# A change to a kernel

A Trainium2 kernel in raw Bass. Each change is traced through the code before it is run; then its result is given, and at the end why.

## The inputs

From the reference program:

~~~python
kernel_name = 'mk_gnn_resnorm_d4_gnn_r32_a80f78'
~~~

The reference program's inputs, by name, type and shape:

~~~text
x: float32 [3125, 128]
src: int32 [100000]
dst: int32 [100000]
edge_attr_64: float32 [100000, 64]
edge_weight: float32 [100000]
node_type_100: int32 [3125]
L0_gnn_Ws: float32 [5, 128, 128]
L0_gnn_bs: float32 [5, 128]
L1_gnn_W1: float32 [128, 128]
L1_gnn_as1: float32 [4, 32]
L1_gnn_ad1: float32 [4, 32]
L1_gnn_b1: float32 [128]
L1_gnn_W2: float32 [128, 128]
L1_gnn_as2: float32 [4, 32]
L1_gnn_ad2: float32 [4, 32]
L1_gnn_b2: float32 [128]
L1_gnn_W3: float32 [128, 128]
L1_gnn_as3: float32 [1, 128]
L1_gnn_ad3: float32 [1, 128]
L1_gnn_b3: float32 [128]
L2_gnn_emb: float32 [100, 128]
L2_gnn_Wd: float32 [64, 128]
L2_gnn_bd: float32 [128]
L2_gnn_Wc: float32 [256, 128]
L2_gnn_bc: float32 [128]
L3_gnn_W1: float32 [128, 128]
L3_gnn_b1: float32 [128]
L3_gnn_W2: float32 [128, 128]
L3_gnn_b2: float32 [128]
~~~

## The kernel

This version passes the check below. Parts that the changes do not touch are left out, as marked.

~~~python
from contextlib import ExitStack
import numpy as np
import concourse.bass as bass
from concourse import mybir
P = 128
N, E, D = 3125, 100000, 128
NB = -(-N // P)
NP_ = NB * P
T = 784
EP = P * T
SLOTS = 4
CT = 14
CT0 = 7
NRBF = 64
SKIP = 1 << 20
BIG = 3.0e38
GB = 3
NG = -(-NB // GB)
# ... lines 19 to 21 left out
WD = 32
# ... lines 23 to 33 left out
GR = 512
NLIST = -(-NB // 2)
NGR = EP // GR + NLIST - 1
SEG = NGR // NLIST
NPOS = NGR * GR
SRC = 2 * P
LO = 2 * P
NHI = NPOS // LO
# ... lines 42 to 55 left out
assert all((EP * i + NLIST * i * (GR - 1)) // (NLIST * GR) <= SEG * i for i in range(1, NLIST + 1))
CSCALE = 2.0 ** 40
NDEN = -(-NP_ // 512)
SZ = CT * (D + 2 * HEADS)
# ... lines 60 to 63 left out
for k, ps in enumerate(PASSES):
# ... lines 65 to 69 left out
GAT1, GAT2, GAT3, CF, GCN1, GCN2 = 5, 6, 7, 8, 9, 10
NDENSE = 11
POST = [range(0, 4), range(4, 7), range(7, NG)]
# ... lines 73 to 79 stand in the diff
        def sb(name, shape, dt=fp32):
            return ctx.enter_context(nc.sbuf_tensor(name, shape, dt))
        def sem(name):
            return ctx.enter_context(nc.semaphore(name))
        def dram(name, shape, dt=fp32):
            return nc.dram_tensor(name, shape, dt, kind="Internal").ap()
        table = {w: dram(f"table{w}", (NP_, w)) for w in (2 * D, D + 2 * HEADS)}
        runs = {w: dram(f"runs{w}", (EP, w)) for w in (D, D + 2 * HEADS)}
        adj = dram("adj", (NP_, NP_))
        runs_cf = dram("runs_cf", (EP, D))
# ... lines 90 to 96 stand in the diff
        dst_f, keep01, keepM, gate = (edges[:, q * T:(q + 1) * T] for q in range(4))
        src_i = edges[:, 4 * T:].bitcast(i32)
        idx = [sb(f"idx{b}", [P, CT], i32) for b in range(SLOTS)]
        GS = sb("GS", [P, 2 * SLOTS * SZ])
        G_all = GS[:, 0:SLOTS * SZ]
        G = [G_all[:, b * SZ:(b + 1) * SZ] for b in range(SLOTS)]
        S_all = GS[:, SLOTS * SZ:]
        S = [S_all[:, b * SZ:(b + 1) * SZ] for b in range(SLOTS)]
# ... lines 105 to 107 left out
        Hx = sb("Hx", [P, NB * (D + 8)])
        dst_i = Hx[:, 0:T].bitcast(i32)
        xT = sb("xT", [P, NP_])
        aggT = sb("aggT", [P, NP_])
        AGG = aggT[:, :].rearrange("p (b d) -> p b d", d=D)
        EMB = R[:, 0:NB * D].rearrange("p (b d) -> p b d", d=D)
        ad_e = sb("ad_e", [P, 4, NP_ // 4])
        ident = sb("ident", [P, P])
# ... lines 116 to 120 left out
        w_raw = aggT[:, 3 * T:3 * T + NL0 * D].rearrange("p (l d) -> p l d", d=D)
# ... lines 122 to 128 left out
        aux = sb("aux", [P, 2 * CT0 * P + SLOTS * CT0 * NRBF])
        eaT_all = aux[:, 0:2 * CT0 * P]
        eaT = eaT_all[0:NRBF + 1, :].rearrange("p (h n) -> p h n", h=2)
        ea_all = aux[:, 2 * CT0 * P:]
# ... lines 133 to 141 left out
        key_hot = [Hx[:, t * (KEYS // 2):(t + 1) * (KEYS // 2)].bitcast(bf16) for t in range(GE)]
# ... lines 143 to 147 left out
        counts = aggT[:, :]
        stairs = GS[:, 4 * GE * P + 2 * GE * NSLOT:4 * GE * P + 2 * GE * NSLOT + 3 * NSLOT]
        steps = stairs[:, 2 * NSLOT:3 * NSLOT]
        rows_a = [GS[:, q * GE * P:(q + 1) * GE * P] for q in range(4)]
        item_t = [GS[:, 4 * GE * P + q * GE * NSLOT:4 * GE * P + (q + 1) * GE * NSLOT] for q in range(2)]
        H0 = T * NLIST
        T1 = 200
        place_flat = GS[:, 2 * SLOTS * SZ - H0:]
        place_sb = place_flat.rearrange("p (t s) -> p t s", s=NLIST)
        assert 2 * SLOTS * SZ - H0 >= 2 * SZ and 2 * SLOTS * SZ - H0 + T1 * NLIST >= SLOTS * SZ
        hsplit = GS[:, H0:H0 + NLIST * HW // 2].bitcast(bf16)
        hsplit4 = hsplit.rearrange("p (b q d) -> p b q d", q=SPLIT, d=D)
# ... lines 160 to 166 stand in the diff
        V_sb = [xT[:, 512 + b * GR:512 + (b + 1) * GR] for b in range(4)]
        best = [R[:, 0:NB * D], ad_flat[:, 0:NB * D]]
        end_idx = Hx[:, GE * KEYS // 2:GE * KEYS // 2 + NLIST * NB].bitcast(i32)
        grp_list = Hx[0:1, GE * KEYS // 2 + NLIST * NB:GE * KEYS // 2 + NLIST * NB + NGR].bitcast(i32)
        l_of, src1, dst1, ldst = (ad_flat[:, q * T:(q + 1) * T] for q in range(4))
        l_eq, l_pos, l_prev, l_last = (xT[:, q * T:(q + 1) * T] for q in range(4))
        pos_hi, pos_val, pos_at = (aggT[:, q * T:(q + 1) * T] for q in range(3))
        pos_act = aggT[:, T:3 * T].rearrange("p (q t) -> p q t", t=T)
        lists = X[:, :, :].rearrange("p b d -> p (b d)")[:, 2400:3200]
        kept = aggT[:, 3 * T + NL0 * D:3 * T + NL0 * D + 208]
# ... lines 177 to 182 left out
        hi_hot = [[ring[:, t * (NHI // 2):(t + 1) * (NHI // 2)].bitcast(fp16) for t in range(CT0)] for ring in (xflat, R)]
        lo_hot_s = [[ring[:, CT0 * NHI // 2 + t * (LO // 2):CT0 * NHI // 2 + (t + 1) * (LO // 2)].bitcast(fp16) for t in range(CT0)] for ring in (xflat, R)]
        lo_far = [xflat[:, 2400 + q * LO:2400 + (q + 1) * LO] for q in range(2)]
        sort_col = [R[:, 2400 + q * 2 * CT0:2400 + (q + 1) * 2 * CT0].rearrange("p (q t) -> p q t", t=CT0) for q in range(2)]
# ... lines 187 to 193 stand in the diff
        dst_row = [S_all[:, j * NP_:(j + 1) * NP_] for j in range(2)]
        pos_exp = [R[:, 0:NP_], xT[:, :]]
# ... lines 196 to 201 stand in the diff
        nodes = sb("nodes", [P, 16, NB])
        nodes_i = sb("nodes_i", [P, 3, NB], i32)
        edge_i = sb("edge_i", [P, 5], i32)
# ... lines 205 to 225 left out
        tmpg = GS[:, 2 * NP_ + 8 * NB * 4:2 * NP_ + 8 * NB * 4 + GB * D].rearrange("p (b d) -> p b d", d=D)
        tmp_h = [GS[:, 8192 + q * GB * D:8192 + (q + 1) * GB * D].rearrange("p (b d) -> p b d", d=D) for q in range(2)]
# ... lines 228 to 230 left out
        na = GS[:, 2 * NP_:2 * NP_ + 8 * NB * 4].rearrange("p (q n) -> p q n", q=8)
        PS = ctx.enter_context(nc.psum_tensor("PS", [P, 8, 512], fp32))
# ... lines 233 to 266 left out
        aggT_ps = sem("aggT_ps")
        aggT_sb = sem("aggT_sb")
# ... lines 269 to 295 left out
        cf_in = sem("cf_in")
        cf_ready = sem("cf_ready")
# ... lines 298 to 308 left out
        sort_ready = sem("sort_ready")
# ... lines 310 to 338 left out
        rows_ps = sem("rows_ps")
        rows_sb = sem("rows_sb")
        pair_exp = sem("pair_exp")
# ... lines 342 to 347 stand in the diff
        acc_T = sem("acc_T")
        acc_used = sem("acc_used")
        den_ps = sem("den_ps")
# ... lines 351 to 360 left out
        def blocks(g):
            return range(GB * g, min(NB, GB * g + GB))
        def span(g):
            return slice(blocks(g)[0], blocks(g)[-1] + 1)
# ... lines 365 to 372 left out
        def ps_rows(bank, g, w):
            return PS[:, bank, 0:w * len(blocks(g))].rearrange("p (b w) -> p b w", w=w)
        def psum_row():
            return PS[:, 0:7, :].rearrange("p k c -> p (k c)")[:, 0:NP_]
# ... lines 377 to 390 left out
        def adj_tile(q):
            slot = adj_slot(q)[0]
            return (G_all, S_all)[slot // 2][:, (slot % 2) * NP_:(slot % 2 + 1) * NP_]
# ... lines 394 to 404 left out
        def _(sp):
# ... lines 406 to 412 left out
            with nc.allow_non_contiguous_dma(reason="small vector, once"):
# ... lines 414 to 416 left out
            with nc.allow_non_contiguous_dma(reason="small vectors, once"):
# ... lines 418 to 443 left out
            def store_table(k, rw):
                for g in range(NG):
                    sp.wait_ge(h_sb, NG * k + g + 1)
                    sp.dma_start(node_rows(table[rw])[:, span(g), 0:WIDTH[k]], rows(Hx, WIDTH[k])[:, span(g), :]).then_inc(table_stored, 16)
# ... lines 448 to 458 left out
            def groups_io(z):
                def bring(q):
# ... lines 461 to 465 left out
                    sp.dma_start(keep8[:, at], srt_keep[g0 * GR:(g0 + 4) * GR].rearrange("(o e) -> o e", o=1).to_broadcast([P, 4 * GR])).then_inc(quad_in[h], 16)
                    if z == 0:
                        sp.dma_start(src8[:, at], srt_src[g0 * GR:(g0 + 4) * GR].rearrange("(o e) -> o e", o=1).to_broadcast([P, 4 * GR])).then_inc(quad_in[h], 16)
                    else:
                        sp.dma_start(hot8[:, 4 * h:4 * h + 4, :], hot_rows[g0:g0 + 4, :, :].rearrange("g p e -> p g e")).then_inc(quad_in[h], 16)
                def store_rows(i):
                    sp.wait_ge(group_sb, z * NGR + i + 1)
                    sp.dma_start(vrow[P + i * GR:P + (i + 1) * GR, :].rearrange("(p j) f -> p (j f)", j=4), T_sb[i % 4]).then_inc(row_stored[i % 4], 16)
                if z == 0:
                    sp.wait_ge(sort_ready, 1)
                    sp.dma_start(srt_src.rearrange("(p e) -> p e", p=QH), src_out).then_inc(sort_stored, 16)
                    sp.dma_start(srt_keep.rearrange("(p e) -> p e", p=QH), keep_out).then_inc(sort_stored, 16)
# ... lines 478 to 532 left out
            for g in range(NG):
                sp.wait_ge(end_in[g], 16 * len(blocks(g)) * NPASS)
            sp.wait_ge(item_stored, 16 * NSLOT)
            for q in range(4 * NB):
# ... lines 537 to 540 left out
                elif NB + 2 <= q < 2 * NB:
                    sp.wait_ge(pair_w, q - NB - 1)
                elif 2 * NB <= q < 2 * NB + SLOTS:
                    sp.wait_ge(pair_w, NB)
# ... lines 545 to 547 left out
            for g in range(NG):
# ... lines 549 to 551 left out
                if full:
                    sp.dma_start(out[a:a + full * P, :].rearrange("(b p) d -> p b d", p=P), X[:, blocks(g)[0]:blocks(g)[0] + full, :]).then_inc(out_stored, 16)
                    n_out += 1
                if n % P:
                    sp.dma_start(out[a + full * P:a + n, :], X[0:n % P, blocks(g)[0] + full, :]).then_inc(out_stored, 16)
# ... lines 557 to 559 left out
        def _(gp):
            count = 0
            def link(ins):
                nonlocal count
                count += 1
                ins.then_inc(chain_g, 1)
                gp.wait_ge(chain_g, count)
# ... lines 567 to 621 left out
            for k, ps in enumerate(PASSES):
# ... lines 623 to 629 left out
                if H:
                    gp.wait_ge(zero_stored, 32)
                    hv = rows(Hx, rw)
                    for b in range(NB):
                        if b % GB == 0:
                            gp.wait_ge(h_sb, NG * k + b // GB + 1)
# ... lines 636 to 689 left out
        def _(act):
# ... lines 691 to 697 left out
            def transposed(dst, ps_sem, sb_sem, g, n0):
                m = P * len(blocks(g))
                act.wait_ge(ps_sem, n0 + g + 1)
                if g == 0 and sb_sem is xT_sb and n0:
                    act.wait_ge(h_ps, n0)
                nc.scalar.copy(dst[:, GB * P * g:GB * P * g + m], PS[:, g % 2, 0:m]).then_inc(sb_sem, 1)
# ... lines 704 to 732 left out
            def item_keys(k, c):
# ... lines 734 to 739 left out
                for t in range(GE + 1):
                    if t < GE:
                        nc.scalar.activation(key_act[t], iota_n, ACT.Abs, bias=key_col[:, t:t + 1], scale=-1.0).then_inc(key_step, 1)
                    if t:
                        act.wait_ge(key_step, step + 1 + t)
                        nc.scalar.activation(key_act[t - 1], key_act[t - 1], ACT.Relu, bias=small[:, 31:32], scale=-CSCALE).then_inc(key_ready, 1)
# ... lines 746 to 765 left out
            def sort_lows(c, b):
# ... lines 767 to 772 left out
                for t in range(CT0 + 1):
                    if t < CT0:
# ... lines 775 to 778 left out
                        nc.scalar.activation(lo_far[t % 2], iota_n[:, 0:LO], ACT.Abs, bias=sort_col[q][:, 1, t:t + 1], scale=sort_col[q][:, 0, t:t + 1]).then_inc(key_step, 1)
# ... lines 780 to 786 left out
            for k, ps in enumerate(PASSES):
# ... lines 788 to 842 left out
                if kind == "gat":
# ... lines 844 to 849 left out
                    for q, groups in enumerate(POST):
                        act.wait_ge(post_arg, len(POST) * (k - GAT1) + q + 1)
                        cs = slice(span(groups[0]).start * H, span(groups[-1]).stop * H)
                        nc.scalar.activation(na[:, 4:6, cs], na[:, 2:4, cs], ACT.Exp).then_inc(post_exp, 1)
                        for g in groups:
                            layer_function(ACT.Relu, k, g)
# ... lines 856 to 863 stand in the diff
            act.wait_ge(rows_sb, 2)
            hx = rows(Hx, WIDTH[GAT3])
            for m in range(NB):
                if m >= 2:
# ... lines 868 to 873 stand in the diff
            act.wait_ge(pair_max, NB)
            nc.scalar.copy(den_rows, PS[0:NDEN, 7, :])
            nc.scalar.copy(xT[:, :], psum_row()).then_inc(acc_sb, 1)
# ... lines 877 to 890 left out
        def _(pe):
            pe.wait_ge(ready_const, 1)
            pe.wait_ge(part_ready, 1)
            nc.tensor.matmul(PS[:, 5, 0:P], small[:, 1:2].to_broadcast([P, P]), ident[:, :], start=True, stop=True)
            nc.tensor.matmul(PS[:, 5, P:P + 1], shift[:, :], small[:, 1:2], start=True, stop=True).then_inc(part_rows, 1)
            pe.wait_ge(part_ready, 2)
            nc.tensor.matmul(PS[:, 5, 2 * P:3 * P], small[:, 8:9].to_broadcast([P, P]), ident[:, :], start=True, stop=True).then_inc(part_rows, 1)
# ... lines 898 to 904 left out
            def dense(d):
                src, w = src_of(d), WIDTH[d]
                for g in range(NG):
# ... lines 908 to 911 left out
                    for n, b in enumerate(blocks(g)):
                        ins = nc.tensor.transpose(PS[:, g % 2, n * P:(n + 1) * P], src[:, b, :], ident[:, :])
# ... lines 914 to 917 left out
            def product(d, g):
# ... lines 919 to 922 left out
                for n, b in enumerate(blocks(g)):
                    o = PS[:, 2 + (NG * d + g) % 2, n * w:(n + 1) * w]
                    ins = nc.tensor.matmul(o, xT[:, b * P:(b + 1) * P], WR[:, d, 0:w], start=True, stop=(d != CF))
                    if d == CF:
                        ins = nc.tensor.matmul(o, aggT[:, b * P:(b + 1) * P], WR[:, NDENSE, 0:w], start=False, stop=True)
                ins.then_inc(h_ps, 1)
            weight(nc.tensor.transpose(PS[:, 4, 0:D], w_raw[:, 0, :], ident[:, :]))
            dense(0)
            for l in range(1, NL0):
                weight(nc.tensor.transpose(PS[:, 4, 0:D], w_raw[:, l, :], ident[:, :]))
            pe.wait_ge(att_ready, 1)
            for j, h in enumerate((HEADS, HEADS, 1)):
                weight(nc.tensor.transpose(PS[:, 4, 0:D], WR[:, GAT1 + j, 0:D], ident[:, :]))
# ... lines 936 to 939 left out
            for q in range(WPB):
                last_dst = WD * q + WD - 1
                ins = nc.tensor.matmul(PS[:, 5, q * NB:(q + 1) * NB], ident[:, last_dst:last_dst + 1].to_broadcast([P, P]), nd(N_CNT),
# ... lines 943 to 945 left out
            nc.tensor.matmul(PS[:, 7, 0:NLIST], small[:, 30:31].to_broadcast([P, P]), lists[:, 0:NLIST], start=True, stop=True)
            nc.tensor.matmul(PS[:, 7, 16:16 + NLIST], tri[:, :], lists[:, 0:NLIST], start=True, stop=True)
            nc.tensor.transpose(PS[0:NLIST, 7, 32:32 + P], lists[:, 16:16 + NLIST], ident[:, :]).then_inc(lists_ps, 1)
            pe.wait_ge(lists_step, LISTS_LAST)
            nc.tensor.transpose(PS[:, 7, 160:160 + NLIST], lists[0:NLIST, 200:200 + P], ident[0:NLIST, 0:NLIST]).then_inc(lists_ps, 1)
            pe.wait_ge(item_step, ITEMS_CHOSEN)
            nc.tensor.transpose(PS[0:NW - 1, 5, 0:P], win[:, 0, 0:NW - 1], ident[:, :]).then_inc(hi_ps, 1)
            pe.wait_ge(lists_step, LISTS_PLACED)
            pe.wait_ge(hi_taken, 1)
            def group_gather(z, i):
# ... lines 956 to 963 left out
                for m in range(2):
                    for q in range(SPLIT):
                        ins = nc.tensor.matmul(PS[:, i % 4, :], h_stage[i % 4][:, (m * SPLIT + q) * D:(m * SPLIT + q + 1) * D],
                                               hot[i % 8][:, m * GR:(m + 1) * GR],
# ... lines 968 to 1003 left out
            for k, ps in enumerate(PASSES):
# ... lines 1005 to 1013 left out
                if kind == "first":
                    pe.wait_ge(h_sb, NG)
                    def filters(i, first=False):
                        for b in range(SLOTS):
# ... lines 1018 to 1022 left out
                            for t in range(CT0):
                                ins = nc.tensor.transpose(PS[0:NRBF, t // 4, (t % 4) * P:(t % 4 + 1) * P],
                                                          ea[b][:, t * NRBF:(t + 1) * NRBF], ident[:, :])
# ... lines 1026 to 1035 left out
                    def sort_chunk(c, b, first=False, last=False):
                        for t in range(CT0):
                            pe.wait_ge(sort_hot, c * CT0 + t + 1)
                            pe.wait_ge(key_ready, c * CT0 + t + 1)
                            for j in range(2):
                                ins = nc.tensor.matmul(PS[:, 6 + j, 0:NHI], lo_hot_s[b % 2][t][:, j * P:(j + 1) * P], hi_hot[b % 2][t],
                                                       start=(first and t == 0), stop=(last and t == CT0 - 1), skip_group_check=True)
# ... lines 1043 to 1052 left out
                    sort_chunk(T // CT0 - 1, SLOTS - 1, last=True)
# ... lines 1054 to 1068 left out
                last = s_rows(SLOTS - 1, ps)[:, ps["CT"] - 1, :]
                ins = nc.tensor.transpose(PS[:, tail_bank(ps), 0:P], last[:, 0:D], ident[:, :])
                if kind == "first":
                    ins = nc.tensor.transpose(PS[:, 5, P:2 * P], s_cf(SLOTS - 1)[:, CT0 - 1, :], ident[:, :])
                if H:
                    nc.tensor.transpose(PS[0:H, 6, P:2 * P], last[:, D:D + H], ident[:, :])
                    ins = nc.tensor.transpose(PS[0:H, 6, 2 * P:3 * P], last[:, D + H:D + 2 * H], ident[:, :])
# ... lines 1076 to 1080 left out
                if kind == "first":
                    pe.wait_ge(sort_sb, 1)
                    for j in range(2):
                        for q in range(4):
                            c = (q % 2) * LO + j * P
                            ins = nc.tensor.transpose(PS[0:QH, 6 + q // 2, c:c + P],
                                                      sorted_sb[:, j * NHI:(j + 1) * NHI].rearrange("p (h q) -> p q h", q=4)[:, q, :], ident[:, :])
                    ins.then_inc(sort_T, 1)
                pe.wait_ge(tail_V, nth + 1)
                ins = nc.tensor.transpose(PS[:, tail_bank(ps), 0:P], V[:, 0:P], ident[:, :])
                if kind == "first":
                    ins = nc.tensor.transpose(PS[:, 5, P:2 * P], V2[:, 0:P], ident[:, :])
                if H:
                    nc.tensor.transpose(PS[:, 6, P:P + H], dV[0:H, 0:P], ident[0:H, 0:H])
                    ins = nc.tensor.transpose(PS[:, 6, 2 * P:2 * P + H], mV[0:H, 0:P], ident[0:H, 0:H])
                ins.then_inc(tail_C, 1)
                if kind == "first":
                    pe.wait_ge(item_step, ITEMS_FLOAT)
                    for q in range(2):
                        for t in range(GE):
                            for half, m in ((0, P), (1, NSLOT - P)):
                                c = t % 2 * NSLOT + half * P
                                nc.tensor.transpose(PS[:, 4 * q + t // 2, c:c + m],
                                                    rows_a[2 * q + half][0:m, t * P:(t + 1) * P], ident[0:m, 0:m])
                    nc.tensor.matmul(PS[:, 3, NSLOT:2 * NSLOT], small[0:NW - 1, 30:31].to_broadcast([NW - 1, P]), steps[0:NW - 1, :], start=True, stop=True).then_inc(item_ps, 1)
                    pe.wait_ge(item_step, ITEMS_TAKEN)
            dense(GAT3)
            pe.wait_ge(dense_step, DENSE_MIN)
# ... lines 1109 to 1122 stand in the diff
                    pe.wait_ge(max_used, g - 1)
                for n, b in enumerate(blocks(g)):
                    ins = nc.tensor.transpose(PS[:, g % 2, n * P:(n + 1) * P], big_max[:, b * P:(b + 1) * P], ident[:, :])
                ins.then_inc(max_T, 1)
            pe.wait_ge(dense_step, DENSE_ROWS)
            for j, q in enumerate((N_ROW1, N_ROW2)):
                if j:
                    pe.wait_ge(rows_sb, 1)
                for b in range(NB):
                    ins = nc.tensor.matmul(PS[:, b // 4, (b % 4) * P:(b % 4 + 1) * P], nodes[:, q, b:b + 1].to_broadcast([P, P]),
# ... lines 1133 to 1150 stand in the diff
            ins.then_inc(den_ps, 1)
            for g in range(NG):
                if g >= 2:
                    pe.wait_ge(acc_used, g - 1)
                for n, b in enumerate(blocks(g)):
                    ins = nc.tensor.transpose(PS[:, g % 2, n * P:(n + 1) * P], xT[:, b * P:(b + 1) * P], ident[:, :])
# ... lines 1157 to 1159 left out
            for r in range(2):
# ... lines 1161 to 1163 left out
                for m in range(NB):
                    q = (2 + r) * NB + m
                    adj_wait(pe, q)
                    for c in range(0, NP_, 512):
                        n = min(512, NP_ - c)
                        ins = nc.tensor.matmul(PS[:, c // 512, 0:n], rows(Hx, D)[:, m, :], adj_tile(q)[:, c:c + n],
# ... lines 1170 to 1174 left out
                for g in range(NG):
                    if g >= 2:
                        pe.wait_ge(gcn_out, r * NG + g - 1)
                    for n, b in enumerate(blocks(g)):
                        ins = nc.tensor.transpose(PS[:, g % 2, n * P:(n + 1) * P], xT[:, b * P:(b + 1) * P], ident[:, :])
# ... lines 1180 to 1182 left out
        def _(dve):
            vec = nc.vector
            count = 0
            def link(ins):
                nonlocal count
                count += 1
                ins.then_inc(chain_v, 1)
                dve.wait_ge(chain_v, count)
            def tt(o, a, b, op):
                return vec.tensor_tensor(o, a, b, op)
            def ts(o, a, s1, s2, op0, op1=None):
                return vec.tensor_scalar(o, a, s1, s2, op0, op1) if op1 is not None else vec.tensor_scalar(o, a, s1, None, op0)
            link(vec.memset(ad_e[:, :, :], 0.0))
            link(vec.memset(FX2[:, :], -BIG))
# ... lines 1197 to 1199 left out
            link(vec.memset(small[:, 30:31], 1.0))
            link(vec.memset(small[:, 31:32], CSCALE))
            link(vec.memset(keep_run[:, :], -BIG))
# ... lines 1203 to 1205 left out
            link(vec.memset(mV[:, 0:1], -BIG))
# ... lines 1207 to 1211 left out
            link(ts(small[:, 1:2], dst_f[:, T - 1:T], 1.0, None, ALU.add))
            ts(small[:, 2:3], dst_f[:, 0:1], 1.0, None, ALU.add).then_inc(part_ready, 1)
# ... lines 1214 to 1216 left out
            link(ts(keepM[:, :], keepM[:, :], BIG, None, ALU.mult))
# ... lines 1218 to 1220 left out
            link(vec.tensor_copy(small[:, 3:4], PS[:, 5, P:P + 1]))
            link(ts(nd(N_T0), nval[:, :], 1.0, None, ALU.add))
# ... lines 1223 to 1225 left out
            link(ts(nd(N_P), nd(N_P), float(P - 1), None, ALU.min))
            vec.tensor_copy(nodes_i[:, 2, :], nd(N_P)).then_inc(p_ready, 1)
            link(tt(small[:, 4:5], small[:, 2:3], small[:, 3:4], ALU.is_equal))
            link(tt(small[:, 5:6], small[:, 1:2], small[:, 2:3], ALU.is_equal))
            tt(small[:, 8:9], small[:, 4:5], small[:, 5:6], ALU.mult).then_inc(part_ready, 1)
            eqf = aggT[:, 0:T]
            link(ts(eqf, dst_f[:, :], dst_f[:, 0:1], None, ALU.is_equal))
            link(vec.tensor_reduce(small[:, 6:7], eqf, AX.X, ALU.add))
            link(tt(small[:, 7:8], small[:, 6:7], small[:, 0:1], ALU.add))
            link(ts(small[:, 7:8], small[:, 7:8], -1.0, None, ALU.add))
            link(ts(small[:, 9:10], small[:, 4:5], -float(SKIP), float(SKIP), ALU.mult, ALU.add))
            link(tt(small[:, 9:10], small[:, 9:10], small[:, 7:8], ALU.add))
            link(vec.tensor_copy(edge_i[:, 0:1], small[:, 7:8]))
            link(vec.tensor_copy(edge_i[:, 1:2], small[:, 9:10]))
# ... lines 1240 to 1243 left out
            link(ts(kBM[:, :], kBM[:, :], BIG, None, ALU.mult))
            dve.wait_ge(setup_in, 16 * N_SETUP)
            for j, h in enumerate((HEADS, HEADS, 1)):
# ... lines 1247 to 1253 left out
            def dense_out(d, g):
                hx = rows(Hx, WIDTH[d])
# ... lines 1256 to 1290 left out
            ts(gate[:, :], gate[:, :], -float(np.pi) / 5.0, float(np.pi) / 2.0, ALU.mult, ALU.add).then_inc(root_arg, 1)
# ... lines 1292 to 1294 left out
            for b in range(NB):
                dve.wait_ge(ends_rows[b % SLOTS], 16 * (b // SLOTS + 1))
                o = place_flat[:, (b % 2) * T:(b % 2 + 1) * T]
                vec.tensor_scalar(o, ends_buf[b % SLOTS].bitcast(i32), nval[:, b:b + 1], 0.0, ALU.is_le, ALU.add,
                                  accum_out=nodes[:, N_CNT, b:b + 1]).then_inc(ends_used, 1)
                dve.wait_ge(ends_used, b + 1)
            link(ts(nd(N_T0), nd(N_P), float(T), None, ALU.mult))
# ... lines 1302 to 1311 left out
            link(ts(nd(N_T1), nd(N_HAS), -float(SKIP), float(SKIP), ALU.mult, ALU.add))
# ... lines 1313 to 1317 left out
            def lists_of():
# ... lines 1319 to 1332 left out
                link(vec.scalar_tensor_tensor(src1, l_of, -float(SRC), src1, ALU.mult, ALU.add))
# ... lines 1334 to 1337 left out
                for m in range(NLIST):
                    link(vec.tensor_scalar(l_is[m], l_of, float(m), 0.0, ALU.is_equal, ALU.add, accum_out=tot[:, m:m + 1]))
# ... lines 1340 to 1355 left out
                link(ts(size, size, float(GR - 1), None, ALU.add))
                floor_of(start, size, 1.0 / GR, tmp_i, tmp)
# ... lines 1358 to 1360 left out
                link(ts(start, start, float(GR), None, ALU.mult))
# ... lines 1362 to 1376 left out
                link(vec.memset(keep01[:, 0:1], 0.0))
                link(ts(l_eq, l_prev, 1.0, None, ALU.is_equal))
                link(vec.scalar_tensor_tensor(pos_val, l_eq, float(GR), src1, ALU.mult, ALU.add))
                link(ts(l_pos, l_pos, -1.0, None, ALU.add))
# ... lines 1381 to 1395 stand in the diff
                out_i = n3(1600, 0)
                base = l_base.unsqueeze(1).to_broadcast([P, NB, NLIST])
                dve.wait_ge(emb_rows, 32 * NB)
                link(ts(nd(N_T0), nd(N_CNT), 1.0, None, ALU.min))
                link(tt(own, cn, base, ALU.subtract))
                link(tt(own, own, nd(N_T0).unsqueeze(2).to_broadcast([P, NB, NLIST]), ALU.mult))
                link(vec.memset(back[:, 0:1, :], 0.0))
                link(vec.tensor_copy(back[:, 1:NB, :], own[:, 0:NB - 1, :]))
                dve.sem_inc(lists_step, 1)
                dve.wait_ge(lists_ps, LISTS_SHIFTED)
                link(tt(by, own, PS[:, 0, 0:NB * NLIST].rearrange("p (b s) -> p b s", s=NLIST), ALU.subtract))
                dve.sem_inc(lists_step, 1)
                link(ts(by, by, 1.0, None, ALU.min))
                link(tt(own, own, base, ALU.add))
                link(ts(own, own, float(P - 1), None, ALU.add))
                link(tt(own, own, by, ALU.mult))
                for r in range(NLIST):
                    link(tt(by, own, l_pick[:, r:r + 1, :].to_broadcast([P, NB, NLIST]), ALU.mult))
# ... lines 1414 to 1421 left out
                for r in range(NLIST):
                    link(ts(by_list, grp, float(r), l_src[:, r:r + 1], ALU.is_equal, ALU.mult))
# ... lines 1424 to 1426 left out
            def item_list():
# ... lines 1428 to 1432 left out
                for q in range(WPB):
                    ins = ts(a.rearrange("p (b q) -> p b q", q=WPB)[:, :, q], nd(N_BLK), float(WPB), float(q), ALU.mult, ALU.add)
                link(ins)
                link(tt(hi, hi, a, ALU.add))
                iv = small[:, 16:18]
                cv = small[:, 18:20]
                link(ts(iv[:, 0:1], nval[:, 0:1], 0.0, None, ALU.add))
                link(ts(iv[:, 1:2], nval[:, 0:1], float(P), None, ALU.add))
# ... lines 1441 to 1444 left out
                link(ts(cv, cv, float(NGRP - 1), None, ALU.min))
# ... lines 1446 to 1452 left out
            def staircase():
# ... lines 1454 to 1460 left out
                ts(steps[0:NW - 1, :], iota_n[0:NW - 1, 0:NSLOT], small[0:NW - 1, 42:43], None, ALU.is_gt).then_inc(item_step, 1)
# ... lines 1462 to 1465 left out
                for q, o in enumerate((item_lo, three(key))):
# ... lines 1467 to 1476 left out
                link(vec.scalar_tensor_tensor(col, blk, -float(WPB), cb, ALU.mult, ALU.add))
                link(ts(col, col, float(WD), None, ALU.mult))
# ... lines 1479 to 1483 left out
                link(ts(cb, cb, -float(WD), None, ALU.mult))
                flat = eaT_all[:, 0:GE * NSLOT]
                fkey = ea_all[:, 0:GE * NSLOT]
                floor_of(fkey, flat, 1.0 / P, GS[:, SLOTS * SZ:SLOTS * SZ + GE * NSLOT].bitcast(i32), lo)
                link(vec.scalar_tensor_tensor(flat, fkey, -float(P), flat, ALU.mult, ALU.add))
                link(tt(three(key), three(key), cb.unsqueeze(1).to_broadcast([P, GE, NSLOT]), ALU.add))
                link(vec.scalar_tensor_tensor(fkey, fkey, float(WD), key, ALU.mult, ALU.add))
                link(ts(lo, key, 0.0, None, ALU.is_ge))
                link(ts(key, key, float(WD - 1), None, ALU.is_le))
# ... lines 1493 to 1501 left out
            vec.tensor_copy(small[0:NW - 1, 42:43], PS[0:NW - 1, 5, 0:1]).then_inc(hi_taken, 1)
            dve.wait_ge(ready_const, 2)
            has = nd(N_HAS).unsqueeze(2).to_broadcast([P, NB, D])
# ... lines 1505 to 1539 left out
            def add_item(item, col, bank=6):
                if not (isinstance(item, int) and item == 0):
                    dve.wait_ge(item_stored, item * 16)
                for j in range(NBANK):
                    n = min(512, KEYS - 512 * j)
                    s0, ns = 512 // WD * j, n // WD
                    own = counts.rearrange("p (s d) -> p s d", d=P)[:, s0:s0 + ns, bass.ds(col, WD)]
# ... lines 1547 to 1551 left out
            def group_scans(z):
                def source_hot(i):
# ... lines 1554 to 1559 left out
                    vec.tensor_scalar(hot[b][:, GR:2 * GR], src_row[b], small[:, 41:42], None, ALU.is_equal, saturate=False).then_inc(hot_made, 1)
# ... lines 1561 to 1594 left out
            def best_out(k, z):
                rv = rows(best[1], D)
                dve.wait_ge(best_max, (z + 1) * (NLIST - 2))
                def arrived(g):
                    dve.wait_ge(end_in[g], 16 * len(blocks(g)) * (k + 1))
                    link(tt(X[:, span(g), :], X[:, span(g), :], rv[:, span(g), :], ALU.max))
                if k < NL0 - 1:
                    for g in range(NG + 2):
                        if g < NG:
                            arrived(g)
                            tt(X[:, span(g), :], X[:, span(g), :], has[:, span(g), :], ALU.mult).then_inc(agg_ready, 1)
# ... lines 1606 to 1613 left out
            for k, ps in enumerate(PASSES):
# ... lines 1615 to 1638 left out
                def chunk(i, b, first):
# ... lines 1640 to 1692 left out
                    else:
# ... lines 1694 to 1712 left out
                        own = lambda t: sr[:, t, 0:D + H]
# ... lines 1714 to 1758 left out
                else:
                    mT = PS[0:H, 6, 2 * P:3 * P]
                    link(vec.tensor_tensor_scan(mV[0:H, 1:P + 1], kBM[0:H, :], mT, -BIG, ALU.min, ALU.max))
# ... lines 1762 to 1799 left out
                def arrived(g):
                    dve.wait_ge(end_in[g], 16 * len(blocks(g)) * (k + 1))
                if not H:
                    for g in range(NG + 2):
                        if g < NG:
                            arrived(g)
                            tt(X[:, span(g), :], rv[:, span(g), :], has[:, span(g), :], ALU.mult).then_inc(agg_ready, 1)
                        if g >= 2:
                            dense_out(k + 1, g - 2)
                else:
                    hx = rows(Hx, rw)
# ... lines 1811 to 1814 left out
                    link(tt(v3(0), hx[:, :, D:D + H], hx[:, :, D + H:D + 2 * H], ALU.add))
                    link(vec.scalar_tensor_tensor(v3(1), v3(0), 0.2, v3(0), ALU.mult, ALU.max))
                    link(ts(v3(7), hasH, BIG, -BIG, ALU.mult, ALU.add))
                    for q, groups in enumerate(POST):
# ... lines 1819 to 1836 left out
                        for g in groups:
                            gs, n = span(g), len(blocks(g))
                            bc = lambda q: v3(q, gs).unsqueeze(3).to_broadcast([P, n, H, C])
                            tt(v4d(X[:, gs, :]), v4d(rv[:, gs, 0:D]), bc(4), ALU.mult)
                            link(tt(v4d(tmpg[:, 0:n, :]), v4d(hx[:, gs, 0:D]), bc(5), ALU.mult))
# ... lines 1842 to 1848 left out
            hx = rows(Hx, WIDTH[GAT3])
            a_s, a_d = hx[:, :, D], hx[:, :, D + 1]
            vec.tensor_reduce(small[:, 20:21], a_s, AX.X, ALU.min).then_inc(dense_step, 1)
            link(vec.memset(den_pick, 0.0))
            link(vec.memset(den_pick[:, P - 1:P], 1.0))
# ... lines 1854 to 1861 stand in the diff
            for m in range(NB):
                adj_wait(dve, m)
                vec.scalar_tensor_tensor(big_max, adj_tile(m), nodes[:, N_POS, m:m + 1], big_max, ALU.min, ALU.max).then_inc(adj_used, 1)
                dve.wait_ge(adj_used, m + 1)
            dve.sem_inc(dense_step, 1)
            for g in range(NG):
                bs = slice(blocks(g)[0], blocks(g)[-1] + 1)
# ... lines 1869 to 1872 left out
            link(ts(nd(N_MAX), nd(N_MAX), small[:, 22:23], None, ALU.add))
            link(tt(nd(N_MAX), nd(N_MAX), a_d, ALU.add))
            link(vec.scalar_tensor_tensor(nd(N_MAX), nd(N_MAX), 0.2, nd(N_MAX), ALU.mult, ALU.max))
# ... lines 1876 to 1884 stand in the diff
                tt(w, w, pos_exp[m % 2], ALU.max).then_inc(pair_max, 1)
# ... lines 1886 to 1891 stand in the diff
            dve.wait_ge(den_ps, 1)
            full = NB // 4 * 4
            den4 = PS[:, 7, 0:32].rearrange("p (q c) -> p c q", c=8)[:, 0:NB // 4, :]
            four = lambda q: nodes[:, q, 0:full].rearrange("p (c q) -> p c q", q=4)
# ... lines 1896 to 1900 left out
            def attention_out(g):
                bs = span(g)
                dve.wait_ge(acc_T, g + 1)
                link(vec.scalar_tensor_tensor(X[:, bs, :], ps_rows(g % 2, g, D), 1.0 / CSCALE, own[:, bs, :], ALU.mult, ALU.add))
                dve.sem_inc(acc_used, 1)
                for b in blocks(g):
# ... lines 1907 to 1912 left out
            def gated_out(g):
                link(tt(X[:, span(g), :], rows(Hx, D)[:, span(g), :], XRES[:, span(g), :], ALU.add))
# ... lines 1915 to 1917 left out
            def gcn_base(r):
                d = GCN1 + r
                dve.wait_ge(h_sb, NG * (d + 1))
                link(tt(base, rows(Hx, D), nd(N_DINV).unsqueeze(2).to_broadcast([P, NB, D]), ALU.mult))
# ... lines 1922 to 1924 left out
            def gcn_sum(r, g):
                dve.wait_ge(gcn_T, r * NG + g + 1)
                for n, b in enumerate(blocks(g)):
# ... lines 1928 to 1939 left out
def kernel(**inputs):
# ... lines 1941 to 1946 left out
    for name, n, fill in (("x", NP_, 0), ("node_type_100", NP_, 0), ("src", EP, 0), ("dst", EP, N),
# ... lines 1948 to 1958 left out
~~~

## The check

Each version is built for the chip and then run in the instruction-level simulator with its race detector on. The run must end, and the outputs must be finite and agree with the reference within bounds. A version can fail by a data race, a semaphore race, a deadlock, NaN or inf, wrong values, a read of memory that it has not written, or a refusal by the build. The simulator fills memory that was never written with NaN and refuses most reads of bytes that still belong to an earlier tile.

## Change 1, to the kernel above

~~~diff
--- before.py
+++ after.py
@@ -73,7 +73,7 @@
 WIDTH = [D] * NL0 + [D + 2 * HEADS, D + 2 * HEADS, D + 2] + [D] * 3
 def program(nc, A, out):
     fp32, i32, i16, bf16 = mybir.dt.float32, mybir.dt.int32, mybir.dt.int16, mybir.dt.bfloat16
-    fp16, fp8 = mybir.dt.float16, mybir.dt.float8e4
+    fp16, fp8, u8 = mybir.dt.float16, mybir.dt.float8e4, mybir.dt.uint8
     ALU, ACT, AX = mybir.AluOpType, mybir.ActivationFunctionType, mybir.AxisListType
     ctx = ExitStack()
     with ctx:
@@ -90,7 +90,7 @@
         starts_ad = dram("starts_ad", (EP, HEADS))
         place = dram("place", (EP, NLIST))
         vrow = dram("vrow", (NPOS + P, D))
-        srt_src = dram("srt_src", (NPOS,), bf16)
+        srt_src = dram("srt_src", (NPOS,), u8)
         srt_keep = dram("srt_keep", (NPOS,), bf16)
         hot_rows = dram("hot_rows", (NGR, P, 2 * GR), fp8)
         edges = sb("edges", [P, 5 * T + SLOTS * CT])
@@ -160,7 +160,7 @@
         hot8 = GS[:, 0:2048].bitcast(fp8).rearrange("p (g e) -> p g e", e=2 * GR)
         keep8 = GS[:, 2048:4096].bitcast(bf16)
         T_sb = [GS[:, 4096 + b * GR:4096 + (b + 1) * GR] for b in range(4)]
-        src8 = GS[:, 6144:8192].bitcast(bf16)
+        src8 = GS[:, 6144:7168].bitcast(u8)
         h_stage = [GS[:, 8192 + b * (HW // 2):8192 + (b + 1) * (HW // 2)].bitcast(bf16) for b in range(4)]
         hot = [hot8[:, b, :] for b in range(8)]
         keep_row, src_row = ([ring[:, b * GR:(b + 1) * GR] for b in range(8)] for ring in (keep8, src8))
@@ -187,7 +187,7 @@
         sorted_sb = xT[:, 0:2 * NHI]
         QH = NHI // 4
         start_f = Hx[0:QH, 0:4 * LO]
-        src_out = Hx[0:QH, 4 * LO:6 * LO].bitcast(bf16)
+        src_out = Hx[0:QH, 4 * LO:5 * LO].bitcast(u8)
         keep_out = Hx[0:QH, 6 * LO:8 * LO].bitcast(bf16)
         ends_buf = [xflat[:, b * T:(b + 1) * T] for b in range(SLOTS)]
         big_max = xT[:, :]
@@ -196,6 +196,7 @@
         soft_w = [ad_flat, X[:, :, :].rearrange("p b d -> p (b d)"), edges[:, 0:NP_]]
         den_rows = aux[0:NDEN, 0:512]
         den_pick = aux[:, 512:512 + 2 * P]
+        w_two = [aux[:, 768:768 + 2560], GS[:, 2 * NP_:2 * NP_ + NP_ - 2560]]
         nval = sb("nval", [P, NB])
         ztype = sb("ztype", [P, NB], i32)
         small = sb("small", [P, 64])
@@ -342,6 +343,8 @@
         pair_max = sem("pair_max")
         pair_w = sem("pair_w")
         pair_mm = sem("pair_mm")
+        pair_two = sem("pair_two")
+        two_mm = sem("two_mm")
         self_arg = sem("self_arg")
         self_exp = sem("self_exp")
         acc_sb = sem("acc_sb")
@@ -856,8 +859,6 @@
                 else:
                     for g in range(NG):
                         layer_function(ACT.Silu, k, g)
-            for g in range(NG):
-                transposed(aggT, aggT_ps, aggT_sb, g, 0)
             for j in range(2):
                 act.wait_ge(rows_ps, j + 1)
                 nc.scalar.copy(dst_row[j], psum_row()).then_inc(rows_sb, 1)
@@ -868,6 +869,7 @@
                     act.wait_ge(pair_max, m - 1)
                 if m >= 3:
                     act.wait_ge(pair_mm, m - 2)
+                    act.wait_ge(pair_two, 2 * ((m - 2) // 2))
                 nc.scalar.activation(pos_exp[m % 2], dst_row[0], ACT.Exp, bias=hx[:, m, D:D + 1])
                 nc.scalar.activation(soft_w[m % 3], dst_row[1], ACT.Exp, bias=nodes[:, N_NEG, m:m + 1]).then_inc(pair_exp, 1)
             act.wait_ge(pair_mm, NB)
@@ -1109,14 +1111,6 @@
             nc.tensor.transpose(PS[0:1, 7, 0:P], small[:, 20:21], ident[:, :]).then_inc(min_ps, 1)
             pe.wait_ge(dense_step, DENSE_ONE)
             nc.tensor.matmul(PS[:, 7, P:P + 1], ones_row[0:1, :], small[0:1, 21:22], start=True, stop=True).then_inc(min_ps, 1)
-            pe.wait_ge(cf_ready, 1)
-            for g in range(NG):
-                if g >= 2:
-                    pe.wait_ge(aggT_sb, g - 1)
-                for n, b in enumerate(blocks(g)):
-                    ins = nc.tensor.transpose(PS[:, g % 2, n * P:(n + 1) * P], AGG[:, b, :], ident[:, :])
-                ins.then_inc(aggT_ps, 1)
-            pe.wait_ge(aggT_sb, NG)
             pe.wait_ge(dense_step, DENSE_MAX)
             for g in range(NG):
                 if g >= 2:
@@ -1133,18 +1127,35 @@
                                            ident[:, :], start=True, stop=True)
                 ins.then_inc(rows_ps, 1)
             pe.wait_ge(rows_sb, 2)
+            pe.wait_ge(cf_ready, 1)
+            for g in range(NG):
+                if g >= 2:
+                    pe.wait_ge(aggT_sb, g - 1)
+                for n, b in enumerate(blocks(g)):
+                    ins = nc.tensor.transpose(PS[:, g % 2, n * P:(n + 1) * P], AGG[:, b, :], ident[:, :])
+                ins.then_inc(aggT_ps, 1)
+            pe.wait_ge(aggT_sb, NG)
             hx = rows(Hx, WIDTH[GAT3])
+            def den_sums(w, first, last):
+                for j in range(NDEN):
+                    n = min(512, NP_ - 512 * j)
+                    own = w[0][:, 512 * j:512 * j + n] if j < 5 else w[1][:, 512 * (j - 5):512 * (j - 5) + n]
+                    ins = nc.tensor.matmul(PS[:, 7, 0:n], den_pick[:, P - 1 - j:2 * P - 1 - j], own,
+                                           start=(first and j == 0), stop=(last and j == NDEN - 1), skip_group_check=True)
+                return ins
             for m in range(NB):
                 pe.wait_ge(pair_w, m + 1)
                 for c in range(0, NP_, 512):
                     n = min(512, NP_ - c)
-                    nc.tensor.matmul(PS[:, c // 512, 0:n], hx[:, m, 0:D], soft_w[m % 3][:, c:c + n],
-                                     start=(m == 0), stop=(m == NB - 1))
-                for j in range(NDEN):
-                    n = min(512, NP_ - 512 * j)
-                    ins = nc.tensor.matmul(PS[:, 7, 0:n], den_pick[:, P - 1 - j:2 * P - 1 - j], soft_w[m % 3][:, 512 * j:512 * j + n],
-                                           start=(m == 0 and j == 0), stop=(m == NB - 1 and j == NDEN - 1), skip_group_check=True)
-                ins.then_inc(pair_mm, 1)
+                    ins = nc.tensor.matmul(PS[:, c // 512, 0:n], hx[:, m, 0:D], soft_w[m % 3][:, c:c + n],
+                                           start=(m == 0), stop=(m == NB - 1))
+                if m < NB - 1:
+                    ins.then_inc(pair_mm, 1)
+                if m == NB - 1 or m % 2 == 0 and m:
+                    q = m // 2
+                    pe.wait_ge(pair_two, 2 * q)
+                    den_sums(w_two, q == 1, False).then_inc(two_mm, 1)
+            den_sums([soft_w[(NB - 1) % 3][:, 0:2560], soft_w[(NB - 1) % 3][:, 2560:NP_]], False, True).then_inc(pair_mm, 1)
             pe.wait_ge(acc_sb, 1)
             for q in range(4):
                 ins = nc.tensor.transpose(PS[:, 7, 8 * q:8 * q + NDEN], den_rows[:, q * P:(q + 1) * P], ident[0:NDEN, 0:NDEN])
@@ -1381,15 +1392,16 @@
                 floor_of(pos_hi, l_pos, 1.0 / LO, l_prev.bitcast(i32), l_eq)
                 link(vec.scalar_tensor_tensor(pos_at, pos_hi, float(LO), l_pos, ALU.mult, ALU.subtract))
                 link(tt(pos_at, pos_at, pos_val, ALU.mult))
-                link(ts(small[:, 40:41], nval[:, 0:1], 1.0, None, ALU.add))
-                link(ts(small[:, 41:42], nval[:, 0:1], float(P + 1), None, ALU.add))
+                link(ts(small[:, 40:41], nval[:, 0:1], 0.0, None, ALU.add))
+                link(ts(small[:, 41:42], nval[:, 0:1], float(P), None, ALU.add))
                 dve.sem_inc(lists_step, 1)
             def sorted_out():
                 dve.wait_ge(sort_T, 1)
                 v = PS[0:QH, 6:8, :].rearrange("p k c -> p (k c)")
                 link(ts(start_f, v, float(GR), -2.0, ALU.is_ge, ALU.mult))
-                link(vec.scalar_tensor_tensor(src_out, start_f, GR / 2.0, v, ALU.mult, ALU.add))
-                ts(keep_out, start_f, 1.0, BIG, ALU.add, ALU.mult).then_inc(sort_ready, 1)
+                link(ts(keep_out, start_f, 1.0, BIG, ALU.add, ALU.mult))
+                link(vec.scalar_tensor_tensor(start_f, start_f, GR / 2.0, v, ALU.mult, ALU.add))
+                ts(src_out, start_f, -1.0, 0.0, ALU.add, ALU.max).then_inc(sort_ready, 1)
             def ends_of():
                 n3 = lambda a, b: ad_flat[:, a:a + NB * NLIST].rearrange("p (b s) -> p b s", s=NLIST)
                 cn, own, back, by = n3(0, 0), n3(400, 0), n3(800, 0), n3(1200, 0)
@@ -1854,8 +1866,6 @@
             dve.wait_ge(min_ps, 1)
             vec.tensor_reduce(small[0:1, 21:22], PS[0:1, 7, 0:P], AX.X, ALU.min).then_inc(dense_step, 1)
             link(vec.memset(big_max, 0.0))
-            dve.wait_ge(cf_in, 16 * NB)
-            tt(AGG[:, :, :], AGG[:, :, :], has, ALU.mult).then_inc(cf_ready, 1)
             dve.wait_ge(min_ps, 2)
             link(ts(small[:, 22:23], PS[:, 7, P:P + 1], -1.0, None, ALU.add))
             link(ts(nd(N_POS), a_s, small[:, 22:23], None, ALU.subtract))
@@ -1876,9 +1886,15 @@
             link(tt(nd(N_ROW1), a_d, nd(N_MAX), ALU.subtract))
             link(ts(nd(N_NEG), a_s, 0.2, None, ALU.mult))
             vec.scalar_tensor_tensor(nd(N_ROW2), a_d, 0.2, nd(N_MAX), ALU.mult, ALU.subtract).then_inc(dense_step, 1)
+            dve.wait_ge(cf_in, 16 * NB)
+            tt(AGG[:, :, :], AGG[:, :, :], has, ALU.mult).then_inc(cf_ready, 1)
             link(tt(nd(N_E1), a_s, a_d, ALU.add))
             link(vec.scalar_tensor_tensor(nd(N_E1), nd(N_E1), 0.2, nd(N_E1), ALU.mult, ALU.max))
             tt(nd(N_SELF), nd(N_E1), nd(N_MAX), ALU.subtract).then_inc(self_arg, 1)
+            for g in range(NG):
+                m = P * len(blocks(g))
+                dve.wait_ge(aggT_ps, g + 1)
+                vec.tensor_copy(aggT[:, GB * P * g:GB * P * g + m], PS[:, g % 2, 0:m]).then_inc(aggT_sb, 1)
             for m in range(NB):
                 w = soft_w[m % 3]
                 dve.wait_ge(pair_exp, m + 1)
@@ -1886,6 +1902,13 @@
                 adj_wait(dve, NB + m)
                 dve.wait_ge(pair_max, m + 1)
                 vec.scalar_tensor_tensor(w, w, 2.0, adj_tile(NB + m), ALU.min, ALU.mult).then_inc(pair_w, 1)
+                if m % 2:
+                    dve.wait_ge(pair_w, m + 1)
+                    if m > 1:
+                        dve.wait_ge(two_mm, m // 2)
+                    last = soft_w[(m - 1) % 3]
+                    tt(w_two[0], last[:, 0:2560], w[:, 0:2560], ALU.add).then_inc(pair_two, 1)
+                    tt(w_two[1], last[:, 2560:NP_], w[:, 2560:NP_], ALU.add).then_inc(pair_two, 1)
             dve.wait_ge(self_exp, 1)
             own = rows(R, D)
             link(tt(own, hx[:, :, 0:D], nd(N_SELF).unsqueeze(2).to_broadcast([P, NB, D]), ALU.mult))
~~~

### Trace

1. The hunks in order.
 - A `u8` dtype is added.
 - `srt_src` becomes u8.
 - `src8` shrinks to `GS[:, 6144:7168]`.
 - `src_out` shrinks to `Hx[0:QH, 4*LO:5*LO]`.
 - `w_two` is new, in `aux` 768..3328 and `GS` 6400..7040.
 - Semaphores `pair_two` and `two_mm` are new.
 - ACT loses the `aggT` transposed copies.
 - ACT gains `act.wait_ge(pair_two, 2 * ((m - 2) // 2))`.
 - PE moves the AGG transposes (banks 0/1) behind `rows_sb` 2.
 - PE adds `den_sums` on bank 7 over pairs, plus a last single.
 - `small[:, 40:42]` drops its +1, and `sorted_out` is reordered.
 - DVE moves the AGG product and takes over the `aggT` copies.
 - DVE adds the pair sums.

2. Sizes. NB = 25, NP_ = 3200, NG = 9, NDEN = 7, NGR = 196 + 12 = 208, NPOS = 106496, NHI = 416, QH = 104. `srt_src` as (104, 1024) u8 takes 1024 bytes per row. `src_out` is 256 fp32 = 1024 bytes. `src8` is 1024 fp32 = 4096 u8 = 8 rows of GR. All match.

3. Values of `sorted_out`. Does subtracting 1 lose the empty position? A real entry is 1..256, plus 512 at a start. `start_f` is -2 or 0, and -2*256 + v restores 1..256; minus 1 gives 0..255, which fits u8 and matches p and p + 128. An empty position becomes 0 and so selects source 0, where formerly it selected nothing and gave 0. A 0 entering a max scan inside a run would already have been harmful, so empty positions must lie outside the runs read at their ends. `keep_out` is linked before `start_f` is overwritten in place, and the overwrite is linked before the last read. Only one operand of the `scalar_tensor_tensor` is in PSUM. This closes on the printed lines.

4. Does `w_two` overlap live data? `aux` holds 1792 + 1792 = 3584 columns; `den_rows` ends at 512, `den_pick` at 768, and `w_two[0]` ends at 3328. The four adjacency slots use `G_all` 0..6400 and start again at the base of `S_all`; with SZ = 14*136 = 1904, that is 7616. So 6400..7040 lies between them. It overlays `na`, whose last printed use is the GAT post stage; ACT's `Exp` there reports through `post_exp`. The wait on that semaphore is among the omitted lines. Nothing printed reads `na` in the pair loop.

5. The moved AGG block. DVE signals `cf_ready` after the last `dense_step`; PE emits the rows, waits `rows_sb` 2, then `cf_ready` 1, then transposes. ACT's row copies need only `rows_ps`, so removing its `aggT` copies lets it arrive sooner. DVE copies group g after `aggT_ps` g+1; PE reuses a bank at g = 2 after `aggT_sb` 1 and at g = 8 after 7. It waits for 9 before the pair matmuls enter banks 0 to 6. Group g's copy overwrites only blocks already transposed. No cycle, and no bank shared without a wait.

6. Counts of the pair loop. PE adds 24 to `pair_mm` for m = 0..23 and one after the final `den_sums`, so ACT's wait for 25 is met. PE calls `den_sums` for pairs at m = 2 (q = 1, `pair_two` 2), m = 4, and finally m = 24 (q = 12, `pair_two` 24). DVE makes 12 pair sums at m = 1, 3, ..., 23, two increments each: 24. DVE at m = 3 waits `two_mm` 1, which PE gives at m = 2 after `pair_w` 3, already given in DVE's trip 2. No deadlock. The first sum has `start` at j = 0 only, and bank 7 accumulates onward to `stop` in the final call; later columns of j = 1..6 are within the first 512.

7. Is each `soft_w` buffer free when ACT overwrites it? At m, ACT writes `soft_w[m % 3]`, last filled for m - 3. Its readers are now the numerator matmul of m - 3 and the DVE pair sum that includes m - 3.
 - m = 4: the buffer held item 1, of pair (0, 1). The sum finishes at `pair_two` 2, and the wait is 2*(2//2) = 2. Covered.
 - m = 3: the buffer held item 0, also of pair (0, 1), again requiring 2. The wait is 2*(1//2) = 0, which is always met.
 - m = 5: item 2, of pair (2, 3), requires 4; the wait is 2*(3//2) = 2.
 - m = 23: item 20, of pair (20, 21), requires 22; the wait is 2*(21//2) = 20.
 Even m are covered and odd m are two increments short.

8. Might another wait of ACT cover odd m? For m = 3 it waits `pair_max` 2 and `pair_mm` 1. DVE's trip 1 issues in order: `tt(w, w, pos_exp[...], ALU.max)` giving `pair_max` 2, then the `scalar_tensor_tensor` giving `pair_w` 2, then a wait, then `tt(w_two[0], last[:, 0:2560], ...)` with `last = soft_w[0]`. `pair_max` 2 therefore arrives before the pair sum has begun. `pair_mm` 1 comes from PE's item 0 matmuls, which need `pair_w` 1 only; `two_mm` is not involved. Nothing reaches ACT from the sum.

9. The opposite direction: could the sum be sure to come first? The DVE sum waits only for `pair_w` 2 (`two_mm` only when m > 1), and nothing makes ACT wait for it. After `pair_max` 2, ACT runs one 3200-column activation into `pos_exp[1]`, then the one into `soft_w[0]`. DVE meanwhile runs one 3200-column `scalar_tensor_tensor`, then reads `soft_w[0]` in two adds. The Trainium skill states that engines run in parallel and are ordered only by semaphores, and its rates (about 0.83 ns per element on ScalarE, about 1.04 ns for a two-tensor fp32 op on VectorE) suggest the overwrite starts before the sum reads. The accesses are unordered whatever the speeds.

10. Weighing. The layout, u8 path, moved transposes and counts close. The ACT write at m = 3 into `soft_w[0]` against DVE's read in the first pair sum has no order, and it repeats at every odd m. Wrong denominators would follow, but the race detector should meet the unordered pair first. The forecast is a data race on `soft_w`.

Verdict before the run: it fails with a data race (chance of passing: 4 in 100).

### Result

The version failed with a data race.

~~~text
RaceCondition: Single-core race (core 0)
WRITE(ad_e) without proper synchronization with prior op READ(ad_e) which is DVE instruction #10030, but this WRITE is only synchronized with DVE instructions through #10028.
Prior Instruction I-98800 : DVE TensorTensor wait:S[pair_w]>=2 out=[dt.float32@aux_set+768:[[3584, 128], [1, 2560]]] in=[dt.float32@ad_e_set:[[3200, 128], [1, 2560]], dt.float32@X_set:[[3200, 128], [1, 2560]]] op=AluOpType.add  update:S[pair_two]++1
Current Instruction I-48465 : ACT Activation out=[dt.float32@ad_e_set:[[3200, 128], [1, 3200]]] in=[dt.float32@GS_set+10816:[[15232, 128], [1, 3200]], dt.float32@nodes_set+178:[[400, 128], [1, 1]], 1, 0] func=ActivationFunctionType.Exp  update:S[pair_exp]++1
~~~

## Trying a fix

Steps 7 to 9 found this fault. The message's ACT `Exp` writes `ad_e`, which is `soft_w[0]`, at m = 3; DVE #10030 is the `w_two[0]` add, while ACT knows DVE only through #10028. Item m - 3 needs `pair_two` 2 * ((m - 1) // 2).

~~~diff
--- before.py
+++ after.py
@@ -870,5 +870,5 @@
                 if m >= 3:
                     act.wait_ge(pair_mm, m - 2)
-                    act.wait_ge(pair_two, 2 * ((m - 2) // 2))
+                    act.wait_ge(pair_two, 2 * ((m - 1) // 2))
                 nc.scalar.activation(pos_exp[m % 2], dst_row[0], ACT.Exp, bias=hx[:, m, D:D + 1])
                 nc.scalar.activation(soft_w[m % 3], dst_row[1], ACT.Exp, bias=nodes[:, N_NEG, m:m + 1]).then_inc(pair_exp, 1)
~~~

The wait becomes 2, 2, 4, 4 for m = 3 to 6 and 22 for m = 23 and 24, so both adds of item m - 3 precede each overwrite. For m = 5 it needs DVE's trip 3, which needs `pair_exp` 4 and `two_mm` 1, both reachable without ACT's trip 5; no cycle appears. What remains is a hidden second fault: left-out users of `aux`, or the u8 values. A pass is likely. Chance of passing: 85 in 100.

The patched version passed the check.

The pass confirms that ACT's refill at odd m now follows both pair adds; the counts already met at even m are unchanged. The patch cures the race and undoes no other line of the change. The `pos_exp[m % 2]` activation stands behind the same wait, though only the `soft_w` one needs it. The patched version was not run on a chip, and no other hunk was tested alone.

## Why change 1 failed

The rule is that of the Trainium skill's overview: engines run in parallel and only semaphores order them. An overwrite therefore has to be ordered after every reader of the old contents on another engine, by a wait of its own or through other waits.

Before the change PE's denominator matmuls read `soft_w` ahead of `pair_mm`, so that wait protected the buffer. A chip could sum item 3's values in place of item 0's and get wrong denominators; not run.

The trace in hindsight. The forecast before the first run was right. Steps 7 and 8 decided it, and both hold.

Step 3's point that empty positions lie outside the runs read rested on scan lines left out, so its last sentence, that this closes on the printed lines, went too far. Step 4's point on `na` rested on a left-out `post_exp` wait. The patched version keeps the u8 path, `w_two` and the moved transposes and passes, so the check met no fault in them.

To carry over. When a rotating buffer gains a later reader on another engine, compute the refill's waits for each kind of trip (here odd and even), and check that they put the refill, directly or through other waits, after the last read of the item being overwritten.
